# A change to a kernel

A Trainium2 kernel in raw Bass. Each change is traced through the code before it is run; then its result is given, and at the end why.

## The inputs

The reference program's inputs, by name, type and shape:

~~~text
x: float32 [4, 256, 256]
ctx_512: float32 [4, 4096, 128]
L0_xattn_Wq: float32 [256, 256]
L0_xattn_bq: float32 [256]
L0_xattn_Wk: float32 [128, 256]
L0_xattn_bk: float32 [256]
L0_xattn_Wv: float32 [128, 256]
L0_xattn_bv: float32 [256]
L0_xattn_Wo: float32 [256, 256]
L0_xattn_bo: float32 [256]
L0_attn_W_qkv: float32 [256, 768]
L0_attn_W_out: float32 [256, 256]
L0_attn_b_out: float32 [256]
L0_ffn_Wq: float32 [256, 256]
L0_ffn_Wk: float32 [256, 256]
L0_ffn_Wv: float32 [256, 256]
L0_ffn_Wo: float32 [256, 256]
L0_ffn_Wff: float32 [256, 256]
L1_xattn_Wq: float32 [256, 256]
L1_xattn_bq: float32 [256]
L1_xattn_Wk: float32 [128, 256]
L1_xattn_bk: float32 [256]
L1_xattn_Wv: float32 [128, 256]
L1_xattn_bv: float32 [256]
L1_attn_wq: float32 [256, 256]
L1_attn_wk: float32 [256, 256]
L1_attn_wv: float32 [256, 256]
L1_ffn_Wq: float32 [256, 256]
L1_ffn_Wk: float32 [256, 256]
L1_ffn_Wv: float32 [256, 256]
L1_ffn_Wo: float32 [256, 256]
L1_ffn_g1: float32 [256]
L1_ffn_b1: float32 [256]
L1_ffn_g2: float32 [256]
L1_ffn_b2: float32 [256]
L1_ffn_Wg: float32 [256, 8]
L1_ffn_W1: float32 [8, 256, 128]
L1_ffn_W2: float32 [8, 128, 256]
~~~

## The kernel

This version passes the check below. Parts that the changes do not touch are left out, as marked.

~~~python
from contextlib import ExitStack
import numpy as np
import concourse.bass as bass
from concourse import mybir
F32 = mybir.dt.float32
BF16 = mybir.dt.bfloat16
U32 = mybir.dt.uint32
ACT = mybir.ActivationFunctionType
ALU = mybir.AluOpType
AX = mybir.AxisListType
P = 128
B, S, D = 4, 256, 256
LC, C = 4096, 128
H, DH = 16, 16
NT = B * S // P
KD = D // P
QT = S // P
EPS_LN = 1e-5
BANK = 512
NE, HID = 8, 128
CONST_COLS = {}
# ... lines 22 to 27 left out
    for quad in range(4):
# ... lines 29 to 32 left out
    for quad in range(4):
# ... lines 34 to 44 left out
    minus_half, half = np.full((P, NT), -0.5, np.float32), np.full((P, NT), 0.5, np.float32)
# ... lines 46 to 50 left out
        at = 0
# ... lines 52 to 56 left out
CH, KT = LC // BANK, LC // P
# ... lines 58 to 62 left out
    def up(self, key):
        self.count[0] += self.by
        if not self.count[1]:
            self.value[key] = self.count[0]
        return self.sem, self.by
# ... lines 68 to 70 left out
    def up(self, signal, key):
        self.last = signal, key
        return signal.up(key)
# ... lines 74 to 76 left out
    def wait_ge(self, signal, key):
        if self.counting:
            return
        value = signal.value[key]
        if self.reached.get(signal.sem.name, 0) < value:
            self.engine.wait_ge(signal.sem, value)
            self.reached[signal.sem.name] = value
class Tally:
    def then_inc(self, sem, by):
        return self
# ... lines 87 to 90 left out
class Banks:
    def __init__(self, k):
        self.k, self.turn, self.odd, self.held, self.let_go = k, 0, 0, set(), {n: [] for n in range(8)}
# ... lines 94 to 103 left out
    def use(self, n, w, job, *let_go):
        for signal, key in self.let_go[n]:
            w.wait_ge(signal, key)
        self.let_go[n] = list(let_go)
        self.k.bank_of[job] = n
        return self.k.bank(n)
class Kernel:
    def __init__(self, nc, ctx, io, out):
        self.nc, self.ctx, self.io, self.out = nc, ctx, io, out
# ... lines 113 to 127 left out
        made = Signal(self.ctx.enter_context(self.nc.semaphore(name)), by, [0, False])
# ... lines 129 to 132 left out
    def sb(self, scope, name, shape, dt=F32):
        return scope.enter_context(self.nc.sbuf_tensor(name, shape, dt))
    def bank(self, n):
        return self.psum[:, n * BANK:(n + 1) * BANK]
    def ps(self, job):
        return self.bank(self.bank_of[job])
# ... lines 139 to 141 left out
    def kept(self, name, n):
# ... lines 143 to 145 left out
class Norm:
    def __init__(self, k, name, x, xn):
        self.k, self.name, self.x, self.xn, self.due = k, name, x, xn, []
# ... lines 149 to 161 left out
        own = slice(t - 3, t + 1)
# ... lines 163 to 166 left out
    def scale(self, e, w):
# ... lines 168 to 175 left out
    own = slice(4 * half, 4 * half + 4)
# ... lines 177 to 181 left out
def turn_half(k, e, w, banks, name, half, src, ready, key=None):
    for kk in range(KD):
        ps = banks.take(w, (name, half, kk), (k.turned_kept, (name, half, kk)))
        for i in range(4):
            t = 4 * half + i
            w.wait_ge(ready, key(t) if key else (name, t))
            made = e.transpose(ps[:, i * P:(i + 1) * P], src[:, t, kk * P:(kk + 1) * P], k.ident)
        made.then_inc(*k.turned.up((name, half, kk)))
def keep_half(k, e, w, name, half, dst, affine=None):
    for kk in range(KD):
        w.wait_ge(k.turned, (name, half, kk))
        to, ps = dst[:, kk, 4 * half * P:(4 * half + 4) * P], k.ps((name, half, kk))
# ... lines 194 to 198 left out
def project_tile(k, e, w, ps, name, t, actT, weights, cols=slice(0, D), blocks=KD):
    for kk in range(blocks):
        made = e.matmul(ps[:, 0:cols.stop - cols.start], actT[:, kk, t * P:(t + 1) * P], weights[:, kk, cols],
                        start=(kk == 0), stop=(kk == blocks - 1))
    made.then_inc(*k.projected.up((name, t)))
def project_T(k, e, w, banks, name, half, m, actT, weights, col0, *let_go):
    ps = banks.take(w, (name, half, m), *let_go)
    for kk in range(KD):
        made = e.matmul(ps, weights[:, kk, col0 + m * P:col0 + (m + 1) * P], actT[:, kk, half * BANK:(half + 1) * BANK],
                        start=(kk == 0), stop=(kk == KD - 1))
# ... lines 209 to 212 left out
GH = 2
# ... lines 214 to 217 left out
HALF = P // 2
MAIN, REST = 0, 1
LOW = 2 * DH
TALL = LOW + 2
NG = H // GH
GROUPS = B * NG
SLOTS = LC // P // 2
UNIT_GROUPS = P // (GH * DH)
UNIT = UNIT_GROUPS * SLOTS
RING = 3
LEAD = 19
# ... lines 229 to 242 stand in the diff
        k.x = self.heads_out = sb(ctx, "x", [P, NT, D])
        self.wo, self.bv, self.bo = sb(ctx, "wo", [P, KD, D]), sb(ctx, "bv", [P, D]), sb(ctx, "bo", [P, D])
        self.outT, self.recip = sb(ctx, "outT", [P, S]), sb(ctx, "recip", [P, QT, GH])
        values = sb(scope, "values0", [P, LC // P, H, DH + 1])
        self.ctxT = sb(scope, "ctxT", [P, LC])
# ... lines 248 to 252 left out
        self.keysT = sb(scope, "keysT", [P, 2, RING, LC], BF16)
        self.values = [values, sb(scope, "values1", [P, LC // P, H, DH + 1])]
        self.queriesT = sb(scope, "queriesT", [P, 2, 2, UNIT_GROUPS, S], BF16)
        self.probs = sb(scope, "probs", [P, RINGP, 4 * S])
# ... lines 257 to 260 left out
        self.wk, self.bk, self.bq = sb(scope, "wk", [P, 1, D]), sb(scope, "bk", [P, KD]), sb(scope, "bq", [P, KD])
        self.wv = sb(scope, "wv", [P, 1, D])
        early = self.values[1][:, :, :, :].rearrange("p k h f -> p (k h f)")
# ... lines 264 to 283 left out
        self.q_out, self.ctx_saved = k.landed("q_out"), k.landed("ctx_saved")
        self.ones_in, self.late_in = k.landed("ones_in"), k.landed("late_in")
        sig = k.sem
        self.ctx_made, self.ctx_kept, self.key_made = sig("ctx_made"), sig("ctx_kept"), sig("key_made")
        self.key_kept, self.split_dve, self.split_pool = sig("key_kept"), sig("split_dve"), sig("split_pool")
        self.x_scaled, self.xT_made, self.xT_kept = sig("x_scaled"), sig("xT_made"), sig("xT_kept")
        self.q_made, self.cleared, self.ones_set = sig("q_made"), sig("cleared"), sig("ones_set")
        self.v_made, self.v_kept = sig("v_made"), sig("v_kept")
# ... lines 292 to 298 stand in the diff
        self.turns = {chunk: n for n, chunk in enumerate(self.chunks)}
    def plan(self):
        due = {}
        def at(slot, job, *numbers):
            due.setdefault(slot, []).append((job,) + numbers)
        for c in range(CH):
            at(FIRST + 2 * c, "turn ctx", 0, c)
        for c in range(CH):
            fill = FIRST + 2 * c + 3 if c else FIRST + 1
# ... lines 308 to 316 left out
        at(FIRST + 8, "split queries", 0)
        at(FIRST + 9, "write queries", 0)
        for piece, slot in enumerate((10, 16, 20, 21)):
            at(FIRST + slot, "read piece", piece)
# ... lines 321 to 339 stand in the diff
                    at(slot + 7, "write parts", u, c // 2)
        for u in range(B * KD):
            at(UNIT * u - 50 if u else FIRST + 10, "read rows", u)
        for i in range(GROUPS):
            if i:
# ... lines 345 to 360 stand in the diff
        at(415, "stream", "bias", 0)
        for b, slot in enumerate(STREAM_STARTS):
# ... lines 363 to 368 stand in the diff
            steady = 2 * (t + LEAD + 1)
            return max(min(steady, GROUPS * MAXES), 0) if t < SLOTS else min(
                steady, GROUPS * MAXES)
        return range(made(t - 1), made(t))
    def ctx_turned(self, b, c):
        return (self.split_dve, ("ctx", c)) if b == 0 and c in self.CTX_ON_VECTOR else (self.ctx_kept, (b, c))
# ... lines 375 to 395 left out
    def tensor(self, e, w):
        k, banks = self.k, Banks(self.k)
        ident = k.ident
        banks.let_go[SUMS] = [(self.cleared, 0)]
        turn = 0
        w.wait_ge(k.const_in, 0)
        def misc(t, job, *let_go):
            nonlocal turn
            choice = (7, 0, 1, 2) if t < -1 else (4, 5, 6, 7)
            turn += 1
            return banks.use(choice[turn % len(choice)], w, job, *let_go)
        def find_max(n, now):
            i, j, qt, c = self.max_at(n)
            u, g = divmod(i, UNIT_GROUPS)
            own = slice(j * HALF, (j + 1) * HALF)
            job, let_go = ("max", n), (self.peaked, n)
            ps = banks.use(4 + n % 3, w, job, let_go) if now < -1 else misc(now, job, let_go)
            w.wait_ge(self.rows_here[u % 2], u)
            if i:
                w.wait_ge(self.keys_here[i % RING], i)
            else:
                w.wait_ge(self.pieces_here[c * self.PIECES // CH], 0)
# ... lines 418 to 463 stand in the diff
                    source = self.ctx_in[:, (b * CH + c) % 2, :, :] if b else self.ctx_first[:, c, :, :]
                    ps = misc(t, ("ctx", b, c), self.ctx_turned(b, c))
                    if b:
                        w.wait_ge(self.ctx_here[(b * CH + c) % 2], (b, c))
                    else:
                        load = 4 if c >= 4 else 2 if c >= 2 else c
                        w.wait_ge(self.first_in[load], load)
                    for i in range(4):
                        made = e.transpose(ps[:, i * P:(i + 1) * P], source[:, i, :], ident)
                    made.then_inc(*self.ctx_made.up((b, c)))
                elif job == "fill keys":
                    u, c = a
                    b, m = divmod(u, KD)
                    let_go = (self.split_dve, ("rest", c)) if u == 0 and c in self.ON_VECTOR else (self.key_kept, (u, c))
                    ps = misc(t, ("keys", u, c), let_go)
                    w.wait_ge(self.wk_in, 0)
# ... lines 480 to 499 stand in the diff
                    for kk in range(KD):
                        for i in range(QT):
# ... lines 502 to 505 left out
                elif job == "make queries":
                    b, = a
                    ps = misc(t, ("q", b), (self.key_kept, ("q", b)) if b else (self.split_dve, ("rest", "q")))
                    w.wait_ge(self.cleared, "wq")
# ... lines 510 to 514 left out
                    made.then_inc(*self.q_made.up(b))
                elif job == "turn shift":
                    i, = a
                    ps = misc(t, ("shiftT", i), (self.shiftT_kept, i)).bitcast(BF16)
                    w.wait_ge(self.cleared, "ident")
# ... lines 520 to 527 left out
                elif job == "make values":
# ... lines 529 to 531 left out
                    w.wait_ge(*self.ctx_turned(b, 2 * p * P // BANK))
                    for e2 in range(2):
                        kt = 2 * p + e2
                        made = e.matmul(ps[:, e2 * D:(e2 + 1) * D], self.ctxT[:, kt * P:(kt + 1) * P], self.wv[:, 0, :],
                                        start=True, stop=True)
# ... lines 537 to 542 stand in the diff
    def max_at(self, n):
        i, r = divmod(n, MAXES)
        step, j = divmod(r, GH)
        qt, c = divmod(step, CH) if i else divmod(step, QT)[::-1]
        return i, j, qt, c
    def gather(self, e, w, ps, i):
        k, W = self.k, GH * (DH + 1)
        w.wait_ge(self.outT_kept, i)
# ... lines 551 to 555 left out
        k, own = self.k, slice(t0, t0 + QT)
# ... lines 557 to 570 left out
    def vector(self, e, w):
        k = self.k
        w.wait_ge(k.const_in, 0)
        e.tensor_copy(self.ident_b[:, :], k.ident).then_inc(*self.cleared.up("ident"))
        e.memset(k.bank(SUMS), 0.0).then_inc(*self.cleared.up(0))
        self.norm_tiles(e, w, 0)
        w.wait_ge(self.wq_in, 0)
        e.tensor_scalar(self.wq, self.wq, DH ** -0.5, None, ALU.mult).then_inc(*self.cleared.up("wq"))
        self.scale_tiles(e, w, 0)
        w.wait_ge(self.bq_in, 0)
        e.tensor_scalar(self.bq[:, :], self.bq[:, :], DH ** -0.5, None, ALU.mult).then_inc(*self.cleared.up("bq"))
        def peak(n):
            r = n % MAXES
            i, j, qt, c = self.max_at(n)
            w.wait_ge(self.max_made[j], n)
            e.tensor_reduce(self.peaks[:, i % 2, j * QT + qt, c:c + 1], k.ps(("max", n)), AX.X, ALU.max).then_inc(
                *self.peaked.up(n))
            if r < MAXES - 1:
                return
            negative, parts = self.shift[:, i % 2, :], self.shift_b[:, i % 2, :, :]
            w.wait_ge(self.peaked, n)
            e.tensor_reduce(negative, self.peaks[:, i % 2, :, :], AX.X, ALU.max, negate=True).then_inc(
                *self.shift_found.up(("max", i)))
            w.wait_ge(self.shift_found, ("max", i))
            if i >= 2:
                w.wait_ge(self.shiftT_made, i - 2)
            e.tensor_copy(parts[:, :, 0], negative).then_inc(*self.shift_found.up(("high", i)))
# ... lines 598 to 606 stand in the diff
                    w.wait_ge(self.ctx_made, (0, c))
                    e.tensor_copy(self.ctxT[:, c * BANK:(c + 1) * BANK], k.ps(("ctx", 0, c))).then_inc(
                        *self.split_dve.up(("ctx", c)))
                elif job == "fill keys" and a[0] == 0 and a[1] in self.ON_VECTOR:
                    c = a[1]
                    n = self.ON_VECTOR.index(c)
                    w.wait_ge(self.key_kept, ("part0", c))
                    if n >= 2:
                        w.wait_ge(self.split_dve, ("part2", self.ON_VECTOR[n - 2]))
                    e.scalar_tensor_tensor(out=self.rest[:, n % 2, :], in0=k.ps(("keys", 0, c)), scalar=self.bk[:, 0:1],
                                           in1=self.staged(0, c, 0), op0=ALU.add, op1=ALU.subtract).then_inc(
                        *self.split_dve.up(("rest", c)))
                elif job == "split rest" and a[0] in self.ON_VECTOR:
                    c, = a
                    w.wait_ge(self.key_kept, ("part1", c))
                    e.tensor_tensor(self.staged(0, c, 2), self.rest[:, self.ON_VECTOR.index(c) % 2, :],
                                    self.staged(0, c, 1), ALU.subtract).then_inc(*self.split_dve.up(("part2", c)))
                elif job == "keep queries":
                    for m in range(KD):
                        own = slice(m * S, (m + 1) * S)
                        w.wait_ge(self.key_kept, ("q0", KD - 1))
# ... lines 628 to 630 left out
                elif job == "split queries":
                    w.wait_ge(self.key_kept, ("q1", 0))
# ... lines 633 to 636 left out
                elif job == "scale x":
                    self.scale_tiles(e, w, QT * a[0])
                elif job == "normalize":
# ... lines 640 to 645 stand in the diff
        both = k.ps(("heads", i))[:, 0:QT * 64].rearrange("p (t w) -> p t w", t=QT)[:, :, 0:GH * (DH + 1)].rearrange(
            "p t (h d) -> p t h d", h=GH)
        w.wait_ge(self.gathered, i)
# ... lines 649 to 652 left out
        for qt in range(QT):
            e.tensor_tensor(
                self.heads_out[:, QT * b + qt, g * GH * DH:(g + 1) * GH * DH].rearrange("p (h d) -> p h d", h=GH),
                both[:, qt, :, 0:DH], self.recip[:, qt, :].unsqueeze(2).to_broadcast([P, GH, DH]), ALU.mult).then_inc(
                *self.heads_scaled.up(i if qt else ("first", i)))
        if g == NG - 1:
            w.wait_ge(self.heads_scaled, i)
            w.wait_ge(self.late_in, 0)
            e.tensor_tensor(self.heads_out[:, QT * b:QT * b + QT, :], self.heads_out[:, QT * b:QT * b + QT, :],
                            self.bv[:, :].unsqueeze(1).to_broadcast([P, QT, D]), ALU.add).then_inc(
# ... lines 663 to 669 stand in the diff
                elif t == 0:
                    self.wait_written(w, 0, 2)
                    self.wait_written(w, 0, 3)
                elif t == RINGP - 2:
# ... lines 674 to 689 stand in the diff
                    if b == 0 and c in self.CTX_ON_VECTOR:
# ... lines 691 to 700 stand in the diff
                    u, c = a
                    b, m = divmod(u, KD)
                    ps = k.ps(("keys", u, c))
                    w.wait_ge(self.bk_in, 0)
                    w.wait_ge(self.key_made, (u, c))
# ... lines 706 to 711 left out
                    e.activation(self.key_f[:, self.turns[u, c] % 2, :], ps, ACT.Identity,
                                 bias=self.bk[:, m:m + 1]).then_inc(*self.key_kept.up((u, c)))
                elif job == "fill half":
                    u, c, h = a
                    w.wait_ge(self.key_made, (u, c) if h else ("half", u, c))
                    self.wait_key_f(w, (u, c))
                    e.activation(self.key_f[:, self.turns[u, c] % 2, h * S:(h + 1) * S], k.ps(("keys", u, c, h))[:, 0:S], ACT.Identity,
                                 bias=self.bk[:, u % KD:u % KD + 1]).then_inc(*self.key_kept.up((u, c) if h else ("half", u, c)))
# ... lines 720 to 725 stand in the diff
                elif job == "split rest" and a[0] in self.ON_VECTOR:
                    c, = a
                    w.wait_ge(self.split_dve, ("rest", c))
                    e.activation(self.staged(0, c, 1), self.rest[:, self.ON_VECTOR.index(c) % 2, :],
                                 ACT.Copy).then_inc(*self.key_kept.up(("part1", c)))
# ... lines 731 to 735 left out
                elif job == "keep queries" or job == "make queries" and a[0]:
                    b = a[0] if a else 0
                    w.wait_ge(self.cleared, "bq")
                    w.wait_ge(self.q_made, b)
# ... lines 740 to 746 left out
                elif job == "split queries":
                    w.wait_ge(self.split_dve, ("rest", "q"))
                    e.activation(self.q_parts[:, 1, :], self.q_rest, ACT.Copy).then_inc(*self.key_kept.up(("q1", 0)))
                elif job == "turn shift":
# ... lines 751 to 753 left out
                    for j in range(GH):
                        own = slice(j * HALF + LOW, j * HALF + TALL)
                        e.activation(self.queriesT[own, REST, u % 2, g, :], k.ps(("shiftT", i)).bitcast(BF16)[own, 0:S],
                                     ACT.Copy).then_inc(*self.shiftT_kept.up(i if j else ("first", i)))
                elif job == "make values":
                    b, p = a
                    w.wait_ge(self.v_made, (b, p))
                    if b >= 2:
                        w.wait_ge(self.weighed, NG * SLOTS * (b - 1) // BLOCK - 1)
                    elif b:
                        w.wait_ge(self.q_made, B - 1)
                        w.wait_ge(self.ctx_made, (0, CH - 1))
                    e.activation(self.values[b % 2][:, 2 * p:2 * p + 2, :, 0:DH],
                                 k.ps(("v", b, p)).rearrange("p (k h d) -> p k h d", k=2, h=H), ACT.Copy).then_inc(
# ... lines 768 to 773 stand in the diff
                if job == "fill keys" and not (a[0] == 0 and a[1] in self.ON_VECTOR):
                    yield tuple(a)
                elif job == "fill half" and a[2]:
                    yield tuple(a[0:2])
# ... lines 778 to 783 left out
    def gpsimd(self, e, w):
# ... lines 785 to 794 left out
        e.memset(self.values[0][:, :, :, DH:DH + 1], 1.0).then_inc(*w.up(self.ones_set, 0))
        for t in range(FIRST, TOTAL + 3):
            for job, *a in self.due.get(t, ()):
# ... lines 798 to 801 left out
                elif job == "make queries" and a[0]:
                    b, = a
                    w.wait_ge(self.q_out, b - 1)
# ... lines 805 to 811 stand in the diff
                    e.memset(self.values[1][:, :, :, DH:DH + 1], 1.0).then_inc(*w.up(self.ones_set, 1))
                elif job == "stream":
                    k.stream.gpsimd_job(e, w, *a)
    def split(self, e, w, key, part):
        k_f = self.key_f[:, self.turns[key] % 2, :]
        w.wait_ge(self.key_kept, key)
        w.wait_last()
        e.tensor_copy(part(0), k_f).then_inc(*w.up(self.split_pool, ("part0",) + key))
        w.wait_last()
        e.tensor_tensor(self.key_r[:, :], k_f, part(0), ALU.subtract).then_inc(*w.up(self.split_pool, ("rest",) + key))
        w.wait_last()
        e.tensor_copy(part(1), self.key_r[:, :]).then_inc(*w.up(self.split_pool, ("part1",) + key))
        w.wait_last()
        e.tensor_tensor(part(2), self.key_r[:, :], part(1), ALU.subtract).then_inc(*w.up(self.split_pool, ("part2",) + key))
    def sync(self, e, w):
# ... lines 827 to 835 left out
        e.dma_start(self.wk[:, :, :], rows_of(io["L0_xattn_Wk"])).then_inc(*self.wk_in.up(0))
# ... lines 837 to 843 left out
        e.dma_start(self.wv[:, :, :], rows_of(io["L0_xattn_Wv"])).then_inc(*self.wv_in.up(0))
        for t in range(FIRST, TOTAL + 3):
            for job, *a in self.due.get(t, ()):
                if job == "load ctx":
                    b, c = a
                    n = b * CH + c
                    if n >= CH + 2:
                        w.wait_ge(self.ctx_made, divmod(n - 2, CH))
                    e.dma_start(self.ctx_in[:, n % 2, :, :],
                                io["ctx_512"][b, c * BANK:(c + 1) * BANK, :].rearrange("(t p) c -> p t c", p=P)).then_inc(
# ... lines 854 to 872 left out
                elif job == "set ones":
                    n, first, last = CONST_COLS["ones"]
# ... lines 875 to 922 left out
class Later:
    def __init__(self, k, first):
        ctx, sb = k.ctx, k.sb
        self.k, self.first = k, first
        k.const_tiles[1] = sb(ctx, "const2", [P, k.io["const2"].shape[1]])
        self.x_old = sb(ctx, "x_old", [P, NT, D])
        self.early = sb(ctx, "early_weights", [P, 6400])
        at = 0
# ... lines 931 to 939 left out
        at = 3 * KD * D + KD * D + D
# ... lines 941 to 976 left out
        ps = take(("ffn0", half, kk), (k.turned_kept, ("ffn0", half, kk)))
# ... lines 978 to 994 left out
        own = slice(2 * pair * BANK, (2 * pair + 2) * BANK)
# ... lines 996 to 1001 left out
    def keep_ctx(self, e, w, b, c, engine):
# ... lines 1003 to 1006 left out
        dst, ps = self.ctx_T[:, b % 2, c * BANK:(c + 1) * BANK], k.ps(("nat", b, c))
        signal, key = self.ctx_kept(b, c)
        (e.tensor_copy(dst, ps) if engine else e.activation(dst, ps, ACT.Copy)).then_inc(*signal.up(key))
    def keep(self, e, w, name, n, job, dst, src, engine):
# ... lines 1011 to 1014 left out
        signal, key = k.kept(name, n)
        (e.tensor_copy(dst, src) if engine else e.activation(dst, src, ACT.Copy)).then_inc(*signal.up(key))
class StreamAttention:
    NKV = P + P // DH
    STEPS = ((0, "heads"), (0, "keep heads"), (2, "out"), (2, "add"), (4, "norm"), (6, "turn"), (6, "keep turn"), (8, "k"),
# ... lines 1020 to 1024 left out
        space, at = l.ctx_T[:, :, :].rearrange("p r n -> p (r n)"), 0
# ... lines 1026 to 1037 left out
        self.ones_set, self.low, self.low_exp = k.sem("attn0_ones"), k.sem("low"), k.sem("low_exp")
        self.v_kept, self.k_kept, self.q_kept = k.sem("attn0_v"), k.sem("attn0_k"), k.sem("attn0_q")
# ... lines 1040 to 1044 left out
        for job in (("next", "keys", 0, 0), ("heads", last), ("keep heads", last), ("next", "keys", 0, 1), ("out", last),
                    ("add", last), ("next", "queries", 0, 0), ("next", "queries", 0, 1), ("scores", 0), ("scores", 1),
                    ("norm", last), ("peaks", 0), ("turn", last), ("keep turn", last), ("exps", 0), ("peaks", 1),
                    ("next", "value rows", 0), ("k", last), ("cut k", last), ("k exp", last), ("q", last),
                    ("cut q", last), ("keys", last), ("v", last), ("keep v", last), ("q exp", last), ("queries", last),
                    ("exps", 1), ("next", "turn", "wq"), ("next", "turn", "wo"), ("kv", last), ("mask", last),
# ... lines 1051 to 1082 left out
        tiles, own = slice(QT * b, QT * b + QT), slice(b * S, (b + 1) * S)
# ... lines 1084 to 1152 left out
        k, own = self.k, slice(QT * b, QT * b + QT)
# ... lines 1154 to 1159 left out
    def scale(self, e, w, name, b):
# ... lines 1161 to 1166 left out
        ps, low = self.k.ps((name + "0", b)), self.low_part[:, 0 if name == "k" else 1, :]
# ... lines 1168 to 1244 left out
        own = l.xnT[:, :, b * S:(b + 1) * S]
# ... lines 1246 to 1273 left out
        k, own = self.k, slice(QT * b, QT * b + QT)
# ... lines 1275 to 1302 left out
    def load(self, e, w, n):
# ... lines 1304 to 1335 left out
class QuerySoftmaxAttention:
# ... lines 1337 to 1340 left out
    def __init__(self, k, l, scope):
# ... lines 1342 to 1351 left out
        sig = k.sem
        self.v_zero, self.scored, self.peaked, self.exped = sig("v_zero"), sig("scored3"), sig("peaked3"), sig("exped3")
        self.scaled, self.weighed, self.out_kept = sig("v_scaled_done"), sig("weighed3"), sig("outT3_kept")
# ... lines 1355 to 1357 left out
        self.due = self.schedule()
    def schedule(self):
        due = {}
        def at(slot, job, *numbers):
            due.setdefault(slot, []).append((job,) + numbers)
# ... lines 1363 to 1365 left out
        for t, slot in enumerate((14, 16, 21, 26, 36, 36, 37, 37)):
            at(slot, "products", t)
            at((slot, 37, 41)[t // 2 - 1 if t >= 4 else 0], "squares", t)
        for c, slot in enumerate((33, 28, 34, 30, 40, 40, 43, 43)):
            at(slot, "turn ctx", c)
        for half, (factor, gelu, add, scale, turn, queries, offset) in enumerate((
                (27, 31, (37, 37), 38, 39, (41, 41), 45), (46, 47, (59, 60), 64, 66, (68, 69), 70))):
# ... lines 1373 to 1386 left out
    def kept(self, name, n):
# ... lines 1388 to 1412 left out
        ps = [banks.use(n, w, ("scores3", q, i), (self.exped, (q, i))) for i, n in enumerate(self.banks_of(q))]
        w.wait_ge(*self.kept("k3", 2 * here + m))
        w.wait_ge(*self.kept("q3", 2 * here + m))
        for kt in range(QT):
# ... lines 1417 to 1421 left out
    def tensor_slot(self, e, w, banks, q):
# ... lines 1423 to 1442 left out
        def bank(job, *let_go):
            if q >= self.PAIRS3:
                return banks.take(w, job, *let_go)
            return banks.use(6 if job in (("ffn0", 1, 1), ("fold3", "bias")) else 7, w, job, *let_go)
# ... lines 1447 to 1544 left out
    def keep_columns(self, e, w, name, half, m, engine):
        k, n = self.k, 2 * half + m
        ps, own = k.ps((name, half, m)), slice(half * BANK, (half + 1) * BANK)
# ... lines 1548 to 1560 left out
        signal, key = self.kept(name, n)
# ... lines 1562 to 1565 left out
        self.norm = Norm(k, "xattn1", k.x, l.xn)
        for q in range(self.SLOTS3):
            self.vector_slot(e, w, q)
    def vector_pair(self, e, w, q):
        first = self.banks_of(q)[0]
# ... lines 1571 to 1761 left out
        e.tensor_tensor(l.norm3[:, half, 1, :], l.norm3[:, half, 0, :], k.constant("half"), ALU.pow).then_inc(
            *w.up(self.rooted, half))
# ... lines 1764 to 1775 left out
class ContextAttention1:
    RING, AHEAD, LEAD = 24, 22, 3
    STEPS = LC // (2 * P)
    ALL = B * STEPS
    def __init__(self, k, l, scope):
# ... lines 1781 to 1787 left out
        sig = k.sem
        self.scored, self.rows_kept, self.shifted = sig("scored4"), sig("rows4_kept"), sig("shifted4")
        self.exped, self.weighed = sig("exped4"), sig("weighed4")
    def parts(self):
        before, steps = self.l.ffn0, self.STEPS
# ... lines 1793 to 1834 left out
    def at(self, n, steps=1):
        return self.ring[:, n % self.RING:n % self.RING + steps, :].rearrange("p n q -> p (n q)")
# ... lines 1837 to 1910 left out
    def vector(self, e, w):
        k, l = self.k, self.l
        norm = Norm(k, "attn1", k.x, l.xn)
        for job, *a in self.parts():
# ... lines 1915 to 1927 left out
            elif job == "exponentials":
                steps = self.last_of(n) + 1 - n
# ... lines 1930 to 1951 left out
    def peak(self, e, w, n):
        b, j = divmod(n, self.STEPS)
        last, run, half = self.STEPS - 1, self.run, self.run[:, 0:2 * S]
        if j >= last - 1:
            w.wait_ge(self.shifted, ("folded", b) if j < last else ("peak", n - 1))
            w.wait_ge(self.rows_kept, n)
            e.tensor_tensor(half, half, self.at(n), ALU.max).then_inc(*self.shifted.up(("peak", n)))
        elif j % 2 and j >= 3:
            w.wait_ge(self.rows_kept, n)
            if j > 3:
                w.wait_ge(self.shifted, ("peak", n - 2))
            elif b:
                w.wait_ge(self.scored, ("peaks", b - 1))
            else:
                w.wait_ge(self.k.projected, ("products", NT - 1))
            e.tensor_tensor(run, run if j > 3 else self.at(n - 3, 2), self.at(n - 1, 2), ALU.max).then_inc(
                *self.shifted.up(("peak", n)))
            if j == last - 2:
                w.wait_ge(self.shifted, ("peak", n))
                e.tensor_tensor(half, half, run[:, 2 * S:4 * S], ALU.max).then_inc(*self.shifted.up(("folded", b)))
# ... lines 1972 to 2065 left out
class HeadRows:
# ... lines 2067 to 2081 left out
    def part(self, n, i):
# ... lines 2083 to 2104 left out
    def write(self, e, w, half, m):
# ... lines 2106 to 2123 left out
    def load(self, m, b):
# ... lines 2125 to 2130 left out
class CausalAttention:
    SCALE = 1.0 / D ** 0.5
    AT = (0, P, P + S, 2 * P + S)
    def __init__(self, k, l, scope):
# ... lines 2135 to 2142 left out
        sig = k.sem
# ... lines 2144 to 2336 left out
class AttentionAndExperts:
    NC, AHEAD = 8, 2
    ROWS, AUG = 96, 98
    SCALE = DH ** -0.5
    def __init__(self, k, l):
        self.k, self.l = k, l
        sb, sig, scope = k.sb, k.sem, k.ctx
# ... lines 2344 to 2540 left out
    def vector_job(self, e, w, job, n):
# ... lines 2542 to 2575 left out
        elif job == "out":
# ... lines 2577 to 2581 left out
            self.norm.tile(e, w, n)
# ... lines 2583 to 2698 left out
    def sync(self, e, w):
        n, first, last = CONST_COLS["ones"]
# ... lines 2701 to 2712 left out
def build(nc, io, out):
    ctx = ExitStack()
    with ctx:
        k = Kernel(nc, ctx, io, out)
        scope = ExitStack()
        first = ContextAttention0(k, scope)
# ... lines 2719 to 2794 left out
~~~

## The check

Each version is built for the chip and then run in the instruction-level simulator with its race detector on. The run must end, and the outputs must be finite and agree with the reference within bounds. A version can fail by a data race, a semaphore race, a deadlock, NaN or inf, wrong values, a read of memory that it has not written, or a refusal by the build. The simulator fills memory that was never written with NaN and refuses most reads of bytes that still belong to an earlier tile.

## Change 1, to the kernel above

~~~diff
--- before.py
+++ after.py
@@ -229,14 +229,16 @@
 TOTAL = GROUPS * SLOTS
 FIRST = -60
 RINGP = 6
-SCORES, SUMS, BLOCK = (0, 1, 2), 3, 2
+HALVES, SUMS, BLOCK = 3, 3, 2
 MAXES = GH * QT * CH
 STREAM_STARTS = (416, 450, 487)
+HALF_JOBS = "fill half", "make half"
+def order(t):
+    return (0, 1) if t % 2 else (1, 0)
 class ContextAttention0:
     ON_VECTOR = (0, 1, 3, 5, 6)
     CTX_ON_VECTOR = (3, 5)
     PIECES = 4
-    HALF_VALUES = {10: (-36, -28), 11: (-20, -14), 12: (-12, -6), 13: (-4, 2), 14: (4, 10), 15: (12, 14)}
     def __init__(self, k, scope):
         self.k, io = k, k.io
         sb, ctx = k.sb, k.ctx
@@ -292,7 +294,7 @@
         self.shift_found, self.shiftT_made, self.shiftT_kept = sig("shift_found"), sig("shiftT_made"), sig("shiftT_kept")
         self.max_made, self.scored = [sig(f"max{j}_made") for j in range(GH)], [sig(f"scored{j}") for j in range(GH)]
         self.peaked, self.exped = sig("peaked"), sig("exped")
-        self.weighed, self.outT_kept = sig("weighed"), sig("outT_kept")
+        self.weighed, self.half_made, self.outT_kept = sig("weighed"), sig("half_made"), sig("outT_kept")
         self.gathered, self.heads_scaled = sig("gathered"), sig("heads_scaled")
         self.due = self.plan()
         self.chunks = list(self.pool_chunks())
@@ -321,19 +323,19 @@
         at(-17, "set ones")
         at(-17, "load x")
         for b in range(1, B):
-            at(6 * b, "norm x", b)
-            at(6 * b + 3, "scale x", b)
-            at(6 * b + 5, "turn x", b)
-            at(6 * b + 7, "make queries", b)
-            at(6 * b + 10, "write queries", b)
+            at(4 * b - 2, "norm x", b)
+            at(4 * b, "scale x", b)
+            at(4 * b + 2, "turn x", b)
+            at(4 * b + 4, "make queries", b)
+            at(4 * b + 8, "write queries", b)
         for u in range(2, B * KD):
             b, m = divmod(u, KD)
             for c in range(CH):
                 slot = UNIT * u - 100 + 8 * c
                 if m == 0:
-                    at(slot - 15, "load ctx", b, c)
-                    at(slot, "turn ctx", b, c)
-                    at(slot + 6, "save ctx", b, c)
+                    at(slot - 31, "load ctx", b, c)
+                    at(slot - 16, "turn ctx", b, c)
+                    at(slot - 10, "save ctx", b, c)
                 at(slot + 2, "fill half", u, c, 0)
                 at(slot + 4, "fill half", u, c, 1)
                 if c % 2:
@@ -345,16 +347,12 @@
                 at(SLOTS * i - 31 if i >= RING else 18 * i - 48, "read keys", i)
             at(SLOTS * i - 2, "turn shift", i)
             if i < GROUPS - 1:
-                at(SLOTS * i + SLOTS + 4, "normalize", i)
+                at(SLOTS * i + SLOTS + 5, "normalize", i)
         for p in range(SLOTS):
             at(FIRST + 18 + p if p < 8 else -27 + p, "make values", 0, p)
             for b in range(1, B):
-                slot = SLOTS * NG * b
-                if p in self.HALF_VALUES:
-                    for e2, after in enumerate(self.HALF_VALUES[p]):
-                        at(slot + after, "make half", b, p, e2)
-                else:
-                    at(slot - 94 + 8 * p, "make values", b, p)
+                for e2 in range(2):
+                    at(SLOTS * NG * b - 110 + 8 * p + 2 * e2, "make half", b, p, e2)
         at(30, "load output weights")
         for n, slot in enumerate((412, 416, 420)):
             at(slot, "stream", "load", n)
@@ -363,6 +361,8 @@
             for after, step in StreamAttention.STEPS:
                 at(slot + after, "stream", step, b)
         at(STREAM_STARTS[1] + 32, "stream", "next turn", 0)
+        for jobs in due.values():
+            jobs.sort(key=lambda job: job[0] not in HALF_JOBS)
         return due
     def maxima(self, t):
         def made(t):
@@ -418,46 +418,101 @@
             e.matmul(ps, self.queriesT[own, MAIN, u % 2, g, qt * P:(qt + 1) * P],
                      self.keysT[own, MAIN, i % RING, c * BANK:(c + 1) * BANK],
                      start=True, stop=True).then_inc(*self.max_made[j].up(n))
-        for t in range(FIRST, TOTAL + 3):
-            maxima = self.maxima(t)
-            if 0 <= t < TOTAL:
-                i, p = divmod(t, SLOTS)
-                u, g = divmod(i, UNIT_GROUPS)
-                w.wait_ge(self.shiftT_kept, i)
-                w.wait_ge(self.ones_in, 0)
-                ps = {}
+        def score(t, j, *steps):
+            i, p = divmod(t, SLOTS)
+            u, g = divmod(i, UNIT_GROUPS)
+            if steps[0] == 0:
+                banks.use((2 * t + order(t).index(j)) % HALVES, w, ("scores", t, j), (self.exped, (t, j)))
+            ps = k.ps(("scores", t, j))
+            for step in steps:
+                e2, plane = divmod(step, 2)
+                kt, own = 2 * p + e2, slice(j * HALF, j * HALF + (TALL if plane == REST else HALF))
+                made = e.matmul(ps[:, e2 * S:(e2 + 1) * S], self.keysT[own, plane, i % RING, kt * P:(kt + 1) * P],
+                                self.queriesT[own, plane, u % 2, g, :], start=(plane == MAIN), stop=(plane == REST))
+            if step == 3:
+                made.then_inc(*self.scored[j].up((t, j)))
+        def both_scores(t):
+            early, late = order(t)
+            for step in range(4):
+                score(t, early, step)
+                score(t, late, step)
+        def half_job(t, part, job, *a):
+            own = slice(part * HALF, (part + 1) * HALF)
+            if job == "fill half":
+                u, c, h = a
+                b, m = divmod(u, KD)
+                name, done = ("keys", u, c, h), (u, c) if h else ("half", u, c)
+                kept, made_by = self.key_kept, self.key_made
+                at, stationary = c * BANK + h * S, self.wk[own, 0, m * P:(m + 1) * P]
+                moving = self.ctxT[own, at:at + S]
+            else:
+                b, p, e2 = a
+                c, at = 2 * p * P // BANK, (2 * p + e2) * P
+                name, done = ("v", b, p, e2), (b, p) if e2 else ("half", b, p)
+                kept, made_by = self.v_kept, self.v_made
+                stationary, moving = self.ctxT[own, at:at + P], self.wv[own, 0, :]
+            if part == 0:
+                misc(t, name, (kept, done))
+                w.wait_ge(*self.ctx_turned(b, c))
+                e.matmul(k.ps(name)[:, 0:S], stationary, moving, start=True, stop=False).then_inc(
+                    *self.half_made.up((job,) + tuple(a)))
+            else:
+                w.wait_ge(self.half_made, (job,) + tuple(a))
+                e.matmul(k.ps(name)[:, 0:S], stationary, moving, start=False, stop=True).then_inc(*made_by.up(done))
+        def weigh(t):
+            if not BLOCK + 1 <= t <= TOTAL + 1:
+                return
+            i, p0 = divmod(t - BLOCK - 1, SLOTS)
+            b, g = divmod(i, NG)
+            w.wait_ge(self.exped, (t - 2, order(t)[1]))
+            for p in range(p0, p0 + BLOCK):
+                w.wait_ge(self.v_kept, (b, p))
+            w.wait_ge(self.ones_set, b % 2)
+            if i:
+                w.wait_ge(self.outT_kept, i - 1)
+            w.wait_ge(self.cleared, 0)
+            for p in range(p0, p0 + BLOCK):
                 for e2 in range(2):
-                    kt = 2 * p + e2
-                    for plane, rows in ((MAIN, HALF), (REST, TALL)):
-                        for j in range(GH):
-                            if j not in ps:
-                                ps[j] = banks.use(SCORES[(2 * t + j) % len(SCORES)], w, ("scores", t, j), (self.exped, (t, j)))
-                            own = slice(j * HALF, j * HALF + rows)
-                            made = e.matmul(ps[j][:, e2 * S:(e2 + 1) * S], self.keysT[own, plane, i % RING, kt * P:(kt + 1) * P],
-                                            self.queriesT[own, plane, u % 2, g, :], start=(plane == MAIN), stop=(plane == REST))
-                            if e2 and plane == REST:
-                                made.then_inc(*self.scored[j].up((t, j)))
+                    for j in range(GH):
+                        quad, half, kt = e2 * GH + j, 2 * j + e2, 2 * p + e2
+                        made = e.matmul(k.bank(SUMS)[32 * quad:32 * quad + DH + 1, 0:S],
+                                        self.values[b % 2][:, kt, g * GH + j, :],
+                                        self.probs[:, (SLOTS * i + p) % RINGP, half * S:(half + 1) * S],
+                                        start=(p == 0), stop=(p == SLOTS - 1))
+            made.then_inc(*self.weighed.up((t - BLOCK - 1) // BLOCK))
+        def even_slot(t, maxima):
+            halves = [job for job in self.due.get(t, ()) if job[0] in HALF_JOBS]
+            w.wait_ge(self.shiftT_kept, t // SLOTS)
+            w.wait_ge(self.ones_in, 0)
+            if not halves:
+                both_scores(t)
+                for n in maxima:
+                    find_max(n, t)
+                return
+            half, = halves
+            early, late = order(t)
+            half_job(t, 0, *half)
+            score(t, early, 0, 1, 2, 3)
             for n in maxima:
                 find_max(n, t)
-            if t % BLOCK == 1 and BLOCK + 1 <= t <= TOTAL + 1:
-                i, p0 = divmod(t - BLOCK - 1, SLOTS)
-                b, g = divmod(i, NG)
-                w.wait_ge(self.exped, (t - 2, 1))
-                for p in range(p0, p0 + BLOCK):
-                    w.wait_ge(self.v_kept, (b, p))
-                w.wait_ge(self.ones_set, b % 2)
-                if i:
-                    w.wait_ge(self.outT_kept, i - 1)
-                w.wait_ge(self.cleared, 0)
-                for p in range(p0, p0 + BLOCK):
-                    for e2 in range(2):
-                        for j in range(GH):
-                            quad, half, kt = e2 * GH + j, 2 * j + e2, 2 * p + e2
-                            made = e.matmul(k.bank(SUMS)[32 * quad:32 * quad + DH + 1, 0:S],
-                                            self.values[b % 2][:, kt, g * GH + j, :],
-                                            self.probs[:, (SLOTS * i + p) % RINGP, half * S:(half + 1) * S],
-                                            start=(p == 0), stop=(p == SLOTS - 1))
-                made.then_inc(*self.weighed.up((t - BLOCK - 1) // BLOCK))
+            score(t, late, 0, 1)
+            half_job(t, 1, *half)
+            score(t, late, 2, 3)
+        def odd_slot(t, maxima):
+            early, late = order(t)
+            if not maxima:
+                both_scores(t)
+                return
+            first = maxima[0]
+            score(t, early, 0)
+            find_max(first + late, t)
+            score(t, early, 1, 2)
+            score(t, late, 0)
+            score(t, early, 3)
+            score(t, late, 1)
+            find_max(first + early, t)
+            score(t, late, 2, 3)
+        def jobs(t):
             for job, *a in self.due.get(t, ()):
                 if job == "turn ctx":
                     b, c = a
@@ -480,20 +535,6 @@
                     w.wait_ge(*self.ctx_turned(b, c))
                     e.matmul(ps, self.wk[:, 0, m * P:(m + 1) * P], self.ctxT[:, c * BANK:(c + 1) * BANK],
                              start=True, stop=True).then_inc(*self.key_made.up((u, c)))
-                elif job == "fill half":
-                    u, c, h = a
-                    b, m = divmod(u, KD)
-                    ps = misc(t, ("keys", u, c, h), (self.key_kept, (u, c) if h else ("half", u, c)))
-                    w.wait_ge(*self.ctx_turned(b, c))
-                    e.matmul(ps[:, 0:S], self.wk[:, 0, m * P:(m + 1) * P], self.ctxT[:, c * BANK + h * S:c * BANK + (h + 1) * S],
-                             start=True, stop=True).then_inc(*self.key_made.up((u, c) if h else ("half", u, c)))
-                elif job == "make half":
-                    b, p, e2 = a
-                    ps = misc(t, ("v", b, p, e2), (self.v_kept, (b, p) if e2 else ("half", b, p)))
-                    w.wait_ge(*self.ctx_turned(b, 2 * p * P // BANK))
-                    kt = 2 * p + e2
-                    e.matmul(ps[:, 0:D], self.ctxT[:, kt * P:(kt + 1) * P], self.wv[:, 0, :], start=True, stop=True).then_inc(
-                        *self.v_made.up((b, p) if e2 else ("half", b, p)))
                 elif job == "turn x":
                     b, = a
                     ps = misc(t, ("xT", b), (self.xT_kept, b))
@@ -537,6 +578,21 @@
                     made.then_inc(*self.v_made.up((b, p)))
                 elif job == "stream":
                     k.stream.tensor_job(e, w, lambda job, *let_go: misc(t, job, *let_go), *a)
+        for t in range(FIRST, TOTAL + 3):
+            maxima = self.maxima(t)
+            if t < 0 or t >= TOTAL:
+                for n in maxima:
+                    find_max(n, t)
+                if t % 2:
+                    weigh(t)
+                jobs(t)
+            elif t % 2:
+                weigh(t)
+                jobs(t)
+                odd_slot(t, maxima)
+            else:
+                even_slot(t, maxima)
+                jobs(t)
         banks.let_go[SUMS] = [(self.outT_kept, GROUPS - 1)]
         self.gather(e, w, banks.use(7, w, ("heads", GROUPS - 1), (self.heads_scaled, GROUPS - 1)), GROUPS - 1)
         return banks
@@ -598,9 +654,7 @@
             w.wait_ge(self.shift_found, ("high", i))
             e.tensor_tensor(parts[:, :, 1], negative, parts[:, :, 0], ALU.subtract).then_inc(
                 *self.shift_found.up(("rest", i)))
-        for t in range(FIRST, TOTAL + 3):
-            for n in self.maxima(t):
-                peak(n)
+        def jobs(t):
             for job, *a in self.due.get(t, ()):
                 if job == "turn ctx" and a[0] == 0 and a[1] in self.CTX_ON_VECTOR:
                     c = a[1]
@@ -640,6 +694,15 @@
                     self.scale_heads(e, w, a[0])
                 elif job == "stream":
                     k.stream.vector_job(e, w, *a)
+        for t in range(FIRST, TOTAL + 3):
+            if 0 <= t < TOTAL and t % 2:
+                jobs(t)
+                for n in reversed(self.maxima(t)):
+                    peak(n)
+            else:
+                for n in self.maxima(t):
+                    peak(n)
+                jobs(t)
     def scale_heads(self, e, w, i):
         k = self.k
         b, g = divmod(i, NG)
@@ -663,7 +726,7 @@
                 *self.heads_scaled.up(("biased", b)))
     def scalar(self, e, w):
         k = self.k
-        for t in range(FIRST, TOTAL + 3):
+        def exponentials(t):
             if 0 <= t < TOTAL:
                 if t >= RINGP:
                     w.wait_ge(self.weighed, (t - RINGP) // BLOCK)
@@ -674,16 +737,18 @@
                     w.wait_ge(self.split_dve, ("part2", self.ON_VECTOR[-1]))
                 elif t == RINGP - 1:
                     w.wait_ge(self.split_dve, ("part2", "q"))
-                for j in range(GH):
+                for j in order(t):
                     w.wait_ge(self.scored[j], (t, j))
                     e.activation(self.probs[:, t % RINGP, 2 * j * S:(2 * j + 2) * S], k.ps(("scores", t, j)),
                                  ACT.Exp).then_inc(*self.exped.up((t, j)))
+        def keep_sums(t):
             if t >= SLOTS + 1 and t % SLOTS == 1 and t <= TOTAL + 1:
                 i = t // SLOTS - 1
                 w.wait_ge(self.weighed, (t - BLOCK - 1) // BLOCK)
                 if i:
                     w.wait_ge(self.gathered, i - 1)
                 e.activation(self.outT[:, :], k.bank(SUMS)[:, 0:S], ACT.Copy).then_inc(*self.outT_kept.up(i))
+        def jobs(t):
             for job, *a in self.due.get(t, ()):
                 if job == "turn ctx":
                     b, c = a
@@ -691,10 +756,10 @@
                         continue
                     w.wait_ge(self.ctx_made, (b, c))
                     if b >= 2:
-                        w.wait_ge(self.ctx_saved, (b - 1, CH - 1))
+                        w.wait_ge(self.ctx_saved, (b - 1, c))
                     if b:
-                        w.wait_ge(self.key_made, (2 * b - 1, CH - 1))
-                        w.wait_ge(self.v_made, (b - 1, SLOTS - 1))
+                        w.wait_ge(self.key_made, (2 * b - 1, c))
+                        w.wait_ge(self.v_made, (b - 1, 2 * c + 1))
                     e.activation(self.ctxT[:, c * BANK:(c + 1) * BANK], k.ps(("ctx", b, c)), ACT.Copy).then_inc(
                         *self.ctx_kept.up((b, c)))
                 elif job == "fill keys":
@@ -720,6 +785,11 @@
                 elif job == "make half":
                     b, p, e2 = a
                     w.wait_ge(self.v_made, (b, p) if e2 else ("half", b, p))
+                    if b >= 2:
+                        w.wait_ge(self.weighed, NG * SLOTS * (b - 1) // BLOCK - 1)
+                    else:
+                        w.wait_ge(self.q_made, B - 1)
+                        w.wait_ge(self.ctx_made, (0, CH - 1))
                     e.activation(self.values[b % 2][:, 2 * p + e2, :, 0:DH],
                                  k.ps(("v", b, p, e2))[:, 0:D].rearrange("p (h d) -> p h d", h=H), ACT.Copy).then_inc(
                         *self.v_kept.up((b, p) if e2 else ("half", b, p)))
@@ -768,6 +838,14 @@
                         *self.v_kept.up((b, p)))
                 elif job == "stream":
                     k.stream.scalar_job(e, w, *a)
+        for t in range(FIRST, TOTAL + 3):
+            if t % 2:
+                keep_sums(t)
+                jobs(t)
+                exponentials(t)
+            else:
+                exponentials(t)
+                jobs(t)
     def pool_chunks(self):
         for t in range(FIRST, TOTAL):
             for job, *a in self.due.get(t, ()):
@@ -805,7 +883,7 @@
                     self.split(e, w, ("q", b), lambda n: self.q_parts[:, n, :])
                 elif job == "norm x":
                     inverse(QT * a[0])
-                elif job == "make values" and a == [1, 0]:
+                elif job == "make half" and a == [1, 0, 0]:
                     w.wait_ge(self.q_made, B - 1)
                     w.wait_ge(self.ctx_made, (0, CH - 1))
                     w.wait_last()
~~~

### Trace

1. Diff in order.
- Constants: `HALVES` replaces `SCORES`. `order(t)` is (0, 1) for odd t and (1, 0) for even t. `HALF_VALUES` goes.
- Semaphore `half_made` is added.
- `plan`: x jobs move to 4b-2 … 4b+8. Context load, turn and save move 16 slots earlier. `normalize` moves by one slot. All values for b≥1 become "make half". Half jobs sort first in a slot.
- Tensor: `score`, `both_scores`, `half_job` (K=128 split into two 64-row matmuls in one misc bank), `weigh`, `even_slot`, `odd_slot`, `jobs`, then a new loop.
- Vector: odd slots run jobs first, then the maxima reversed.
- Scalar: the `j` order changes. Odd slots run keep_sums, jobs, exponentials. "turn ctx" waits on chunk `c` in `ctx_saved`, `key_made` and `v_made`, where it waited on the last chunk.
- Scalar "make half" gains waits on `weighed`, or on `q_made` and `ctx_made`. The GpSimd trigger for the ones becomes `[1, 0, 0]`.

2. Are half jobs dropped or doubled? `jobs(t)` no longer handles them, and `even_slot` unpacks `half, = halves`. UNIT = 4·16 = 64. Fill halves sit at 64u-98+8c and 64u-96+8c, residues 6 and 0 mod 8, from 30 to 408. Make halves sit at 128b-110+8p+2·e2, residues 2 and 4, from 18 to 396. All slots are even, distinct and inside [0, 512), so each runs exactly once.

3. Do the two row tiles collide in one bank? Part 0 has `start=True, stop=False` and increments `half_made`. Part 1 does `w.wait_ge(self.half_made, (job,) + tuple(a))` before writing. The skill page on PSUM reports collisions for writes from different row tiles into one bank; this wait orders the two. Between them come at most two `find_max` calls, which take the next two of the four misc banks, and score writes to banks 0..2. No foreign `first_mm` clears the open group. `made_by` rises only at part 1, so the reader sees both parts.

4. Score banks: `(2 * t + order(t).index(j)) % 3`. At t=0, j=1 takes bank 0 and j=0 takes bank 1. At t=1, j=0 takes bank 2 and j=1 takes bank 0, after exped (0,1). Scalar exponentiates in the same `order(t)`. `use` runs at step 0 only. Both row tiles write separate banks.

5. `weigh(t)` at odd t covers slots t-3 and t-2 and waits `(t - 2, order(t)[1])`. t-2 has the same parity, so this is its last exponential. At t=3 the probabilities of 0 and 1 are complete. Ring reuse at t=6 waits weighed 0, made at slot 3. For i=1, SUMS starts at t=19, after outT_kept 0 at scalar slot 17. The last call is t=513, index 255.

6. Reversed maxima: slot t makes n = 2t+38 and 2t+39. Could the group-closing n, r=31, be handled before r=30? 2t+39 ≡ 31 mod 32 gives t ≡ 12 mod 16, an even slot, which is not reversed. In odd slots tensor issues first+1 then first, and vector peaks in that order. `peaked` is counted in vector order.

7. Deadlock across reordered loops: in an odd slot tensor runs weigh, jobs, scores and scalar runs keep_sums, jobs, exponentials, in step. In an even slot half part 0 needs a misc bank last used several misc jobs back and a chunk turned earlier (b=1, p=0 at 18, chunk 0 at 12). The late score follows part 1, and scalar keeps the half only after its exponentials; nothing in part 1 needs that keep. No cycle appears.

8. values: for b=2, the wait is weighed 63, made at slot 129, and the write is at 146. For b=1, q_made 3 comes at slot 16 and the first make half at 18. The ones trigger matches an existing job. v_kept (b, 15) comes at 128b+12, and its weigh is at 128b+17.

9. ctxT reuse per chunk: readers of chunk c are the fills of both units and values p=2c, 2c+1. `key_made (2b-1, c)` and `v_made (b-1, 2c+1)` cover them because matmuls complete in program order. For b=2, c=7: v_made (1,15) is at slot 140 and the turn at 196. For b=1 the slots of the u=1 fills are left out.

10. The remaining reader is the save DMA. The old wait was `self.ctx_saved, (b - 1, CH - 1)`: every save of the previous batch had been counted, so only the full total could meet it. The new one is `(b - 1, c)`. `ctx_saved` is one semaphore, `k.landed("ctx_saved")`. The saves of b=1 are issued at 128-110+8c = 18, 26, … 74. Scalar's first such wait, for b=2, c=0, is at slot 140. By then up to eight saves have been issued on that semaphore.

11. Does anything make the count for (1, 0) belong to save (1, 0)? If the b=1 saves are the first counted, the value is 16. Each DMA posts up to 16 separate increments. The skill page on DMA says completion is not FIFO per issuing engine, and that with two DMAs in flight on one semaphore a wait for the first's count can be met by the second's early increments. Save (1, 1) needs only `ctx_kept (1, 1)`, not the completion of (1, 0), in any printed line. Different increments might therefore meet the wait for 16, and likewise for c=1..6, unless scalar already knows by then that the saves are complete. If it does not, scalar may overwrite chunk 0 while its save still reads it. The neighbouring code keeps separate semaphores for overlapping transfers: `ctx_here[(b * CH + c) % 2]`, `keys_here[i % RING]`, `first_in[load]`. The save branch itself is left out, so a wait there between successive saves cannot be excluded.

12. Context loads: (1,0) at slot -3 and (1,1) at 5 use both buffers. (1,2) waits ctx_made (1,0), turned at 12, before 13. The x jobs keep their order norm, scale, turn, queries, write; `q_out` b-1 is waited before queries b are split.

13. Weighing: the tensor rearrangement holds together in slots, banks and counts. The weakened ordering left in doubt is the DMA wait in steps 10 and 11: a mid-stream value of a shared DMA semaphore with later DMAs able to add to it. A race detector should report that as a semaphore race, ahead of any data effect. One remaining doubt is the unseen save branch, where an inter-save wait would close it.

Verdict before the run: it fails with a semaphore race (chance of passing: 35 in 100).

### Result

The version passed the check. It also gave the right result on a Trainium2 chip.

## Why change 1 passed

A near version deadlocked:

~~~text
DeadlockException: Deadlock detected!
simulate(): machine quiescent with 21 timeline(s) still parked — deadlock:
  core 0 I-13575: parked on SemWait { wait: SyncWait { sync_type: semaphore, id: 169, ant_name: Some("gathered"), wait_mode: sem_ge_imm, wait_value: Some(1), wait_reg: None }, receive_overhead_ns: 7 }
  core 0 I-17775: parked on SemWait { wait: SyncWait { sync_type: semaphore, id: 143, ant_name: Some("ctx_made"), wait_mode: sem_ge_imm, wait_value: Some(10), wait_reg: None }, receive_overhead_ns: 8 }
[cut]
~~~

From that version to this one:

~~~diff
--- before.py
+++ after.py
@@ -362,4 +362,6 @@
                 at(slot + after, "stream", step, b)
         at(STREAM_STARTS[1] + 32, "stream", "next turn", 0)
+        for jobs in due.values():
+            jobs.sort(key=lambda job: job[0] not in HALF_JOBS)
         return due
     def maxima(self, t):
~~~

The tensor queue does a slot's half job first: `half_job(t, 0, *half)` takes a misc bank, two maxima take two more, and only then does `jobs(t)` run. The scalar queue walks `self.due` in list order. The misc banks rotate through four, and each reuse waits until the previous tenant is kept. Both queues must therefore meet the half job first, which `jobs.sort(key=lambda job: job[0] not in HALF_JOBS)` ensures. This rule comes from the code.

Slot 20 holds `"turn ctx"` for (1, 1) and `"make half"` for (1, 0, 1), with the turn planned first. Unsorted, scalar waits for `ctx_made`, whose tenth increment is (1, 1), before keeping the half. If one more misc job precedes the turn on the tensor queue, the turn gets the half's bank and waits for that keep, closing the cycle. Such a job is likely a fill for u=1, whose plan lines are left out.

The message fits. `ctx_made` is parked at 10. `gathered` at 1 is likely vector in `normalize` at slot 21, past slot 20's maxima, so tensor stopped between those and the gather. The 10 could also be the queue loading (1, 3) in slot 21. The tensor's own wait is cut. With the sort, scalar frees the bank first.

The trace in hindsight. Step 7 went wrong in its reasoning, though its "No cycle appears" held for this version. It said "nothing in part 1 needs that keep" and stopped there, without asking whether later jobs of the same slot need it. Step 1 recorded that half jobs sort first, yet no step examined the sort. The slots computed in step 2 and the `turn ctx` plan line put two jobs in slot 20. Counting misc uses there gives one half, two maxima and the turn, so a single further job wraps onto the half's bank. Whether that further job exists cannot be read from the printed lines; the deadlock of the near version shows the sort to be load-bearing. Step 7 was also loose in saying that the late score follows part 1: `score(t, late, 0, 1)` precedes part 1, and only `score(t, late, 2, 3)` follows it.

Steps 10 and 11 made the forecast. The rule about two DMAs in flight on one semaphore is correctly taken from the skill page, but it applies only if the saves can overlap, and the save branch is left out. The pass means that the detector reported no such race. It does not show whether any line orders the saves, and neither this run nor the correct chip result proves that the hazard is absent there.

To carry over. When one queue hoists a job ahead of its slot's list, check that the queue which frees that job's rotating bank also takes it first. Count the bank uses in a slot that holds both the hoisted job and another one.
